# A change to a kernel

A Trainium2 kernel in Tile for eight cores. Each change is traced through the code before it is run; then its result is given, and at the end why.

## The inputs

From the reference program:

~~~python
kernel_name = 'mk_seq_preln_d1_jaxref_r4_345135'
~~~

The reference program's inputs, by name, type and shape, before any split over the cores:

~~~text
L0_attn_x: bfloat16 [1, 2048, 512]
L0_attn_ln1_g: bfloat16 [512]
L0_attn_ln1_b: bfloat16 [512]
L0_attn_ln2_g: bfloat16 [512]
L0_attn_ln2_b: bfloat16 [512]
L0_attn_tm_g: bfloat16 [512]
L0_attn_tm_b: bfloat16 [512]
L0_attn_time_decay: bfloat16 [512]
L0_attn_time_first: bfloat16 [512]
L0_attn_Wk: bfloat16 [512, 512]
L0_attn_Wv: bfloat16 [512, 512]
L0_attn_Wr: bfloat16 [512, 512]
L0_attn_Wo: bfloat16 [512, 512]
L0_attn_bo: bfloat16 [512]
L0_attn_cm_g: bfloat16 [512]
L0_attn_cm_b: bfloat16 [512]
L0_attn_Wck: bfloat16 [512, 2048]
L0_attn_Wcv: bfloat16 [2048, 512]
L0_attn_Wcr: bfloat16 [512, 512]
L0_ffn_gate_w: bfloat16 [512, 32]
L0_ffn_e_bias: bfloat16 [32]
L0_ffn_Wu: bfloat16 [32, 512, 256]
L0_ffn_Wd: bfloat16 [32, 256, 512]
L0_ffn_Wsu: bfloat16 [512, 1024]
L0_ffn_Wsd: bfloat16 [1024, 512]
~~~

## The kernel

This version passes the check below.

~~~python
import concourse.bass as bass
import concourse.tile as tile
from concourse import mybir
from concourse.replica_groups import get_cc_xor_peer_info
BF = mybir.dt.bfloat16
F32 = mybir.dt.float32
I32 = mybir.dt.int32
U32 = mybir.dt.uint32
AF = mybir.ActivationFunctionType
OP = mybir.AluOpType
AX = mybir.AxisListType
GROUPS = [list(range(8))]
def input_shard_spec():
    return {"L0_attn_x": (None, ("core_a", "core_b", "hbm"), None)}
def kernel(tc, ins, outs):
    nc = tc.nc
    ins = {k.replace("L0_attn_", "").replace("L0_ffn_", ""): v for k, v in ins.items()}
    out = outs[0]
    with tc.sbuf_pool(name="wts", bufs=1) as W, tc.sbuf_pool(name="act", bufs=1) as A, tc.sbuf_pool(
        name="exp", bufs=9
    ) as E, tc.sbuf_pool(name="tmp", bufs=2) as M, tc.psum_pool(name="ps", bufs=1) as PS, tc.tile_pool(name="hop", bufs=1, space=bass.MemoryType.DRAM) as D:
        ET = mybir.EngineType
        with tc.manual_schedule(engines={ET.PE, ET.DVE, ET.Activation, ET.Pool}):
            def gate(ins_list, after):
                for d in ins_list:
                    tc.add_manual_dep(
                        d.ins,
                        after.ins.name,
                        mybir.DependencyInfo(mybir.DependencyClass.Sync, mybir.DependencyReason.DATA),
                        reason="keep the DMA queues short around an exchange",
                    )
            x = A.tile([128, 2, 512], BF, name="x")
            xsrc = ins["x"][0].rearrange("(p t) n -> p t n", t=2)
            vb = W.tile([128, 6, 4], BF, name="vb")
            vec = W.tile([128, 4, 4], F32, name="vec")
            vecc = W.tile([128, 2, 4], F32, name="vecc")
            vec_names = ["time_decay", "tm_g", "tm_b", "time_first", "cm_g", "cm_b"]
            def bvec(name, eng, n=512):
                v = W.tile([128, n], BF, name="b_" + name)
                return v, eng.dma_start(out=v[:], in_=ins[name][None, :].broadcast_to([128, n]))
            def wload(name, kk, n, pat="(p k) n -> p k n", pieces=1):
                w = W.tile([128, kk, n], BF, name="w_" + name)
                src = ins[name].rearrange(pat, k=kk)
                ds = []
                for i in range(pieces):
                    s = slice(i * kk // pieces, (i + 1) * kk // pieces)
                    ds.append(nc.sync.dma_start(out=w[:, s, :], in_=src[:, s, :]))
                return w, ds
            nc.sync.dma_start(out=x[:, 0, :], in_=xsrc[:, 0, :])
            for i in range(6):
                nc.scalar.dma_start(out=vb[:, i, :], in_=ins[vec_names[i]].rearrange("(p k) -> p k", k=4))
            nc.sync.dma_start(out=x[:, 1, :], in_=xsrc[:, 1, :])
            g1, _ = bvec("ln1_g", nc.sync)
            b1, _ = bvec("ln1_b", nc.sync)
            wv, _ = wload("Wv", 4, 512)
            wr, _ = wload("Wr", 4, 512)
            wo, _ = wload("Wo", 4, 512)
            mhalf = W.tile([128, 1], F32, name="mhalf")
            nc.vector.memset(mhalf[:], -0.5)
            tab = W.tile([128, 1], F32, name="tab")
            nc.scalar.activation(out=tab[:], in_=mhalf[:], func=AF.Exp)
            bo = W.tile([128, 512], BF, name="bo")
            nc.vector.memset(bo[:], 0.0)
            nc.sync.dma_start(out=bo[0:1, :], in_=ins["bo"][None, :])
            g2, _ = bvec("ln2_g", nc.sync)
            b2, _ = bvec("ln2_b", nc.sync)
            wcr, _ = wload("Wcr", 4, 512)
            wck, d_ck = wload("Wck", 4, 2048, pieces=2)
            wcv, d_cv = wload("Wcv", 16, 512, pat="(k p) n -> p k n", pieces=2)
            gw, d_gw = wload("gate_w", 4, 32)
            ebias, d_eb = bvec("e_bias", nc.sync, 32)
            wsu, d_su = wload("Wsu", 4, 1024)
            wsd, d_sd = wload("Wsd", 8, 512, pat="(k p) n -> p k n")
            gate2 = d_ck[1:] + d_cv + d_gw + [d_eb] + d_su + d_sd
            warm = W.tile([128, 512], BF, name="warm")
            nc.vector.memset(warm[:], 0.0)
            ones = W.tile([128, 128], BF, name="ones")
            nc.vector.memset(ones[:], 1.0)
            hal1 = A.tile([128, 9, 4], F32, name="hal1")
            hal2 = A.tile([128, 9, 4], F32, name="hal2")
            nc.vector.memset(hal1[:], 0.0)
            nc.vector.memset(hal2[:], 0.0)
            vev = A.tile([128, 8, 8], F32, name="vev")
            pid = nc.vector.partition_id()
            tl_i = W.tile([128, 256], I32, name="tl_i")
            nc.gpsimd.iota(tl_i[:], pattern=[[-1, 2], [-2, 128]], base=255, channel_multiplier=0)
            cf_i = W.tile([128, 8], I32, name="cf_i")
            nc.gpsimd.iota(cf_i[:], pattern=[[-256, 8]], base=7 * 256, channel_multiplier=0)
            ident = W.tile([128, 128], F32, name="ident")
            nc.gpsimd.memset(ident[:], 0.0)
            nc.gpsimd.affine_select(
                out=ident[:], in_=ident[:], compare_op=OP.not_equal, fill=1.0, base=0, pattern=[[-1, 128]], channel_multiplier=1
            )
            iot_i = W.tile([128, 32], I32, name="iot_i")
            nc.gpsimd.iota(iot_i[:], pattern=[[1, 32]], base=0, channel_multiplier=0)
            iot = W.tile([128, 32], F32, name="iot")
            nc.gpsimd.tensor_copy(out=iot[:], in_=iot_i[:])
            identb = W.tile([128, 128], BF, name="identb")
            nc.gpsimd.tensor_copy(out=identb[:], in_=ident[:])
            def late_consts():
                nc.gpsimd.tensor_copy(out=vecc[:], in_=vb[:, 4:6, :])
                tri = W.tile([128, 128], BF, name="tri")
                nc.gpsimd.memset(tri[:], 1.0)
                nc.gpsimd.affine_select(
                    out=tri[:], in_=tri[:], compare_op=OP.is_ge, fill=0.0, base=0, pattern=[[1, 128]], channel_multiplier=-1
                )
                io_i = W.tile([128, 256], I32, name="tl_i")
                nc.gpsimd.iota(io_i[:], pattern=[[1, 256]], base=1, channel_multiplier=0)
                slots = W.tile([128, 256], BF, name="slots")
                nc.gpsimd.tensor_copy(out=slots[:], in_=io_i[:])
                return tri, slots
            wps = PS.tile([128, 512], F32, name="acc0")
            def keep_warm(n, dst=None):
                for i in range(n):
                    nc.tensor.matmul(wps[:] if dst is None else dst[i % len(dst)], warm[:, 0:128], warm[:], start=True, stop=True)
            init_y = [PS.tile([128, 512], F32, name=f"yT{i}") for i in range(2)]
            init_c = PS.tile([128, 512], F32, name="cbb")
            def stats(src, eps, nm):
                st = M.tile([128, 6], F32, name="st" + nm)
                mv = M.tile([128, 2], F32, name="mv" + nm)
                nc.vector.bn_stats(out=st[:], in_=src)
                nc.vector.bn_aggr(out=mv[:], in_=st[:])
                n = len(eps)
                ve = M.tile([128, n], F32, name="ve" + nm)
                rs = M.tile([128, n], F32, name="rs" + nm)
                for i, (sc, ep) in enumerate(eps):
                    nc.vector.tensor_scalar(
                        out=ve[:, i : i + 1], in0=mv[:, 1:2], scalar1=sc, scalar2=ep, op0=OP.mult, op1=OP.add
                    )
                nc.gpsimd.tensor_tensor(out=rs[:], in0=ve[:], in1=mhalf[:].broadcast_to([128, n]), op=OP.pow)
                return mv, rs
            def normalize(dst, src, mv, rs):
                nc.vector.tensor_scalar(out=dst, in0=src, scalar1=mv[:, 0:1], scalar2=rs, op0=OP.subtract, op1=OP.mult)
            def transpose(src, wide):
                ps = [
                    PS.tile([128, 2, 128], F32, name=f"yT{i}") if wide else PS.tile([128, 2, 128], F32, name="mm", bufs=3)
                    for i in range(2)
                ]
                tp = [ps[k // 2][:, k % 2, :] for k in range(4)]
                for k in range(4):
                    nc.tensor.transpose(tp[k], src[:, k::4], ident[:])
                return ps, tp
            def affine_cols(dst, src, g, b):
                for k in range(4):
                    if k < 2:
                        nc.scalar.activation(
                            out=dst[:, k, :], in_=src[k], func=AF.Identity, scale=g[:, k : k + 1], bias=b[:, k : k + 1]
                        )
                    else:
                        nc.vector.tensor_scalar(
                            out=dst[:, k, :], in0=src[k], scalar1=g[:, k : k + 1], scalar2=b[:, k : k + 1], op0=OP.mult, op1=OP.add
                        )
            def broadcast(dst, src):
                with tc.collective(replica_groups=GROUPS, shared_outs=[dst], sems=1) as cc:
                    (recv,) = cc.sems
                    inc = cc.remote_dma_broadcast_einops(dst, src, remote_sem=recv, repeat="R p f -> S p R f")
                    cc.wait_inc(recv, inc, acquire=[dst])
            def alternate(*gens):
                gens = list(gens)
                while gens:
                    for g in list(gens):
                        try:
                            next(g)
                        except StopIteration:
                            gens.remove(g)
            a = [A.tile([128, 512], F32, name=f"a{t}") for t in range(2)]
            xlnT = [A.tile([128, 4, 132], F32, name=f"xlnT{t}") for t in range(2)]
            xhi = [A.tile([128, 4, 128], BF, name=f"xhi{t}") for t in range(2)]
            xlo = [A.tile([128, 4, 128], BF, name=f"xlo{t}") for t in range(2)]
            last1 = A.tile([128, 4], F32, name="last1")
            td, tmg, tmb, tf = [vec[:, i, :] for i in range(4)]
            cmg, cmb = vecc[:, 0, :], vecc[:, 1, :]
            decT = W.tile([128, 4, 256], F32, name="decT")
            fac = W.tile([128, 8, 4], F32, name="fac")
            omtf = W.tile([128, 4], F32, name="omtf")
            st0 = [None, None]
            def ln1(t):
                mv, rs = st0[t] = stats(x[:, t, :], [(1.0 + 1e-12, 1e-17), (1.0, 1e-5)], "0")
                yield
                t0 = M.tile([128, 512], F32, name="af")
                nc.vector.scalar_tensor_tensor(
                    out=t0[:], in0=x[:, t, :], scalar=mv[:, 0:1], in1=g1[:], op0=OP.subtract, op1=OP.mult
                )
                if t == 1:
                    nc.gpsimd.tensor_copy(out=vec[:, 0, :], in_=vb[:, 0, :])
                    nc.gpsimd.tensor_copy(out=vec[:, 1:4, :], in_=vb[:, 1:4, :])
                    nc.gpsimd.tensor_scalar(out=omtf[:], in0=tf, scalar1=-1.0, scalar2=1.0, op0=OP.mult, op1=OP.add)
                    for h in range(4):
                        nc.scalar.activation(out=decT[:, h, :], in_=tl_i[:], func=AF.Exp, scale=td[:, h : h + 1])
                    for h in range(4):
                        nc.scalar.activation(out=fac[:, :, h], in_=cf_i[:], func=AF.Exp, scale=td[:, h : h + 1])
                yield
                x1 = M.tile([128, 512], F32, name="big")
                nc.vector.scalar_tensor_tensor(out=x1[:], in0=t0[:], scalar=rs[:, 0:1], in1=b1[:], op0=OP.mult, op1=OP.add)
                mv1, rs1 = stats(x1[:], [(1.0, 1e-12)], "1")
                yield
                xn = M.tile([128, 512], F32, name="xn")
                normalize(xn[:], x1[:], mv1, rs1[:])
                _, tp = transpose(xn, t == 1)
                keep_warm(2)
                yield
                affine_cols(xlnT[t][:, :, 1:129], tp, tmg, tmb)
                if t == 1:
                    nc.vector.tensor_copy(out=last1[:], in_=xlnT[1][:, :, 128])
                nc.vector.tensor_copy(out=xhi[t][:], in_=xlnT[t][:, :, 1:129])
                nc.vector.tensor_sub(out=xlo[t][:], in0=xlnT[t][:, :, 1:129], in1=xhi[t][:])
            keep_warm(2, [y_[:] for y_ in init_y])
            keep_warm(1, [init_c[:]])
            keep_warm(25)
            alternate(ln1(0), ln1(1))
            broadcast(hal1[:, 1:9, :], last1[:])
            def mm_tok(ps, hi, lo, w, off=0):
                n = 0
                for src in (hi, lo):
                    for k in range(4):
                        nc.tensor.matmul(ps[:], src[:, k, off : off + 128], w[:, k, :], start=n == 0, stop=n == 7)
                        n += 1
            mhi = [A.tile([128, 4, 128], BF, name=f"mhi{t}") for t in range(2)]
            mlo = [A.tile([128, 4, 128], BF, name=f"mlo{t}") for t in range(2)]
            r = [A.tile([128, 512], F32, name=f"r{t}") for t in range(2)]
            vpart = A.tile([128, 2, 4], F32, name="vpart")
            def mix_self(t):
                mt = A.tile([128, 4, 128], F32, name=f"hgT{t}")
                m = [mt[:, k, :] for k in range(4)]
                for k in range(4):
                    nc.scalar.activation(out=m[k], in_=xlnT[t][:, k, 1:129], func=AF.Copy, scale=tf[:, k : k + 1])
                return m
            def mix(t, m):
                mixT = M.tile([128, 4, 128], F32, name="mixT")
                prev = xlnT[0][:, :, 1:129] if t == 1 else xlnT[1][:, :, 0:128]
                for k in range(4):
                    nc.vector.scalar_tensor_tensor(
                        out=mixT[:, k, :], in0=prev[:, k, :], scalar=omtf[:, k : k + 1], in1=m[k], op0=OP.mult, op1=OP.add
                    )
                nc.scalar.activation(out=mhi[t][:], in_=mixT[:], func=AF.Copy)
                return mixT
            def mixlo(t, mixT):
                nc.vector.tensor_sub(out=mlo[t][:], in0=mixT[:], in1=mhi[t][:])
            def vmm(t):
                ps = PS.tile([128, 4, 128], F32, name="mm", bufs=3)
                for h in range(4):
                    n = 0
                    for src in (xhi[t], xlo[t]):
                        for k in range(4):
                            nc.tensor.matmul(ps[:, h, :], wv[:, k, h::4], src[:, k, :], start=n == 0, stop=n == 7)
                            n += 1
                return ps
            def vred(t, ps):
                for h in range(4):
                    junk = M.tile([128, 128], F32, name="junk")
                    nc.vector.scalar_tensor_tensor(
                        out=junk[:],
                        in0=ps[:, h, :],
                        scalar=1.0,
                        in1=decT[:, h, t * 128 : (t + 1) * 128],
                        op0=OP.mult,
                        op1=OP.mult,
                        accum_out=vpart[:, t, h : h + 1],
                    )
            def rmm(t):
                ps = PS.tile([128, 512], F32, name="mm", bufs=3)
                mm_tok(ps, mhi[t], mlo[t], wr)
                return ps
            def rsig(t, ps):
                nc.scalar.activation(out=r[t][:], in_=ps[:], func=AF.Sigmoid)
            vps0 = vmm(0)
            vps1 = vmm(1)
            mself1 = mix_self(1)
            mself0 = mix_self(0)
            vred(0, vps0)
            m1 = mix(1, mself1)
            vred(1, vps1)
            broadcast(vev[:], vpart[:].rearrange("p t h -> p (t h)"))
            tri, slots = late_consts()
            mixlo(1, m1)
            keep_warm(2)
            r1ps = rmm(1)
            nc.vector.tensor_copy(out=xlnT[1][:, :, 0], in_=hal1[:, bass.ds(pid, 1), :].rearrange("p o k -> p (o k)"))
            m0 = mix(0, mself0)
            mixlo(0, m0)
            rsig(1, r1ps)
            keep_warm(2)
            vo = PS.tile([128, 512], F32, name="yT0")
            nc.tensor.matmul(vo[:], ones[:], bo[:], start=True, stop=False)
            r0ps = rmm(0)
            rsig(0, r0ps)
            for t in range(2):
                nc.gpsimd.tensor_scalar(
                    out=a[t][:], in0=x[:, t, :], scalar1=st0[t][0][:, 0:1], scalar2=st0[t][1][:, 1:2], op0=OP.subtract, op1=OP.mult
                )
            vsc = A.tile([128, 8, 2, 4], F32, name="vsc")
            vev4 = vev[:].rearrange("p c (t h) -> p c t h", t=2)
            g_vev = nc.vector.tensor_mul(out=vsc[:], in0=vev4, in1=fac[:, :, None, :].broadcast_to([128, 8, 2, 4]))
            gate(gate2, g_vev)
            vmix = A.tile([128, 4], F32, name="vmix")
            nc.vector.tensor_reduce(out=vmix[:], in_=vsc[:].rearrange("p c t h -> p h (c t)"), op=OP.add, axis=AX.X)
            vB = A.tile([128, 2, 4], BF, name="vB")
            nc.vector.tensor_copy(out=vB[:, 0], in_=vmix[:])
            nc.vector.tensor_sub(out=vB[:, 1], in0=vmix[:], in1=vB[:, 0])
            for j in range(2):
                for h in range(4):
                    nc.tensor.matmul(
                        vo[:], vB[:, j, h : h + 1].broadcast_to([128, 128]), wo[:, h, :], start=False, stop=j == 1 and h == 3
                    )
            xx2 = x2 = [A.tile([128, 512], F32, name=f"x2{t}") for t in range(2)]
            chi = [A.tile([128, 4, 132], BF, name=f"chi{t}") for t in range(2)]
            clo = [A.tile([128, 4, 132], BF, name=f"clo{t}") for t in range(2)]
            rc = [A.tile([128, 512], F32, name=f"r{t}") for t in range(2)]
            khi = [A.tile([128, 16, 128], BF, name=f"khi{t}") for t in range(2)]
            klo = [A.tile([128, 16, 128], BF, name=f"klo{t}") for t in range(2)]
            last2 = A.tile([128, 4], F32, name="last2")
            def rcmm(t):
                ps = PS.tile([128, 512], F32, name="mm", bufs=3)
                mm_tok(ps, chi[t], clo[t], wcr, off=2)
                nc.scalar.activation(out=rc[t][:], in_=ps[:], func=AF.Sigmoid)
            def ln2(t):
                nc.vector.tensor_mul(out=r[t][:], in0=r[t][:], in1=vo[:])
                if t == 1:
                    yield
                nc.vector.tensor_add(out=x2[t][:], in0=r[t][:], in1=a[t][:])
                yield
                mv2, rs2 = stats(x2[t][:], [(1.0, 1e-12)], "2")
                yield
                t0 = M.tile([128, 512], F32, name="af")
                nc.vector.scalar_tensor_tensor(
                    out=t0[:], in0=x2[t][:], scalar=mv2[:, 0:1], in1=g2[:], op0=OP.subtract, op1=OP.mult
                )
                c1 = M.tile([128, 512], F32, name="big")
                nc.vector.scalar_tensor_tensor(out=c1[:], in0=t0[:], scalar=rs2[:], in1=b2[:], op0=OP.mult, op1=OP.add)
                mv3, rs3 = stats(c1[:], [(1.0, 1e-12)], "3")
                yield
                cn = M.tile([128, 512], F32, name="xn")
                normalize(cn[:], c1[:], mv3, rs3[:])
                if t == 1:
                    yield
                _, tp = transpose(cn, t == 1)
                if t == 0:
                    keep_warm(2)
                yield
                xcT = M.tile([128, 4, 128], F32, name="mixT")
                affine_cols(xcT, tp, cmg, cmb)
                if t == 1:
                    nc.vector.tensor_copy(out=last2[:], in_=xcT[:, :, 127])
                nc.vector.tensor_copy(out=chi[t][:, :, 2:130], in_=xcT[:])
                nc.vector.tensor_sub(out=clo[t][:, :, 2:130], in0=xcT[:], in1=chi[t][:, :, 2:130])
                yield
            def kcmm(src, off):
                for ig in range(4):
                    ps = PS.tile([128, 512], F32, name="mm", bufs=3)
                    for j in range(4):
                        ii = ig * 4 + j
                        n = 0
                        for s in (chi[src], clo[src]):
                            for k in range(4):
                                nc.tensor.matmul(
                                    ps[:, j * 128 : (j + 1) * 128],
                                    wck[:, k, ii * 128 : (ii + 1) * 128],
                                    s[:, k, off : off + 128],
                                    start=n == 0,
                                    stop=n == 7,
                                )
                                n += 1
                    rl = M.tile([128, 512], F32, name="af")
                    nc.scalar.activation(out=rl[:], in_=ps[:], func=AF.Relu)
                    sq = M.tile([128, 512], F32, name="big")
                    nc.vector.tensor_mul(out=sq[:], in0=rl[:], in1=rl[:])
                    sl = slice(ig * 4, ig * 4 + 4)
                    sq4 = sq[:].rearrange("p (i t) -> p i t", i=4)
                    nc.scalar.activation(out=khi[src][:, sl, :], in_=sq4, func=AF.Copy)
                    nc.vector.tensor_sub(out=klo[src][:, sl, :], in0=sq4, in1=khi[src][:, sl, :])
                    yield
            def vcmm(src, nm, part, ps=None, n=8):
                if ps is None:
                    ps = PS.tile([128, 512], F32, name=nm)
                for ii in range(part * n, part * n + n):
                    for s, kk in enumerate((khi[src], klo[src])):
                        nc.tensor.matmul(ps[:], kk[:, ii, :], wcv[:, ii, :], start=ii == 0 and s == 0, stop=ii == 15 and s == 1)
                return ps
            keep_warm(28)
            l0, l1 = ln2(0), ln2(1)
            for step in (l0, l0, l0, l1, l0, l1, l1, l0):
                next(step)
            rcmm(0)
            next(l1)
            next(l1)
            k0 = kcmm(0, 2)
            next(k0)
            next(k0)
            next(l1)
            next(l1)
            for t in range(2):
                nc.gpsimd.tensor_add(out=xx2[t][:], in0=x2[t][:], in1=x[:, t, :])
            broadcast(hal2[:, 1:9, :], last2[:])
            hsel = A.tile([128, 4], F32, name="hsel")
            g_hal2 = nc.gpsimd.tensor_copy(out=hal2[:, 0, :], in_=hal2[:, 0, :])
            next(k0)
            next(k0)
            rcmm(1)
            vc1 = vcmm(0, "acc1", 0)
            nc.vector.tensor_copy(out=hsel[:], in_=hal2[:, bass.ds(pid, 1), :].rearrange("p o k -> p (o k)"))
            nc.vector.tensor_copy(out=chi[1][:, :, 1], in_=hsel[:])
            nc.vector.tensor_sub(out=clo[1][:, :, 1], in0=hsel[:], in1=chi[1][:, :, 1])
            vcmm(0, "acc1", 1, vc1)
            X1 = [A.tile([128, 512], F32, name=f"a{t}") for t in range(2)]
            hhi = A.tile([128, 4, 2, 128], BF, name="hhi")
            hlo = A.tile([128, 4, 2, 128], BF, name="hlo")
            hb_y = W.tile([128, 4, 512], BF, name="decT")
            hb = hb_y[:, 0:2, :]
            ysb = hb_y[:, 2:4, :].rearrange("p a (b c) -> p (a b) c", b=2)
            S = A.tile([128, 2, 4, 256], BF, name="khi0")
            ST = A.tile([128, 4, 4, 128], BF, name="klo0")
            hgT = [A.tile([128, 4, 256], BF, name=f"hgT{i}") for i in range(2)]
            scb = A.tile([128, 4, 128], BF, name="xlo0")
            nc.gpsimd.memset(scb[:], 0.0)
            cbg = A.tile([128, 4, 512], BF, name="khi1")[:, :, 0:256]
            memb = A.tile([128, 2, 4], BF, name="memb")
            cnt_i = A.tile([128, 4], I32, name="cnt_i")
            def topk_eq(src, kk, n, nm):
                mx = M.tile([128, 8], F32, name="mx8" + nm)
                ix = M.tile([128, 8], U32, name="ix8" + nm)
                eq = M.tile([128, kk, n], F32, name="eq" + nm)
                nc.vector.max(out=mx[:], in_=src)
                nc.vector.max_index(out=ix[:], in_max=mx[:], in_values=src)
                nc.vector.tensor_tensor(
                    out=eq[:],
                    in0=iot_i[:, None, :n].broadcast_to([128, kk, n]),
                    in1=ix[:, :kk, None].broadcast_to([128, kk, n]),
                    op=OP.is_equal,
                )
                return eq
            banks = []
            turns = [0]
            def bank():
                turns[0] += 1
                return banks[turns[0] % 4]
            def fresh():
                return PS.tile([128, 512], F32, name="mm", bufs=3)
            def moe_in(t, vc):
                nc.vector.tensor_mul(out=rc[t][:], in0=rc[t][:], in1=vc[:])
                nc.vector.tensor_add(out=X1[t][:], in0=rc[t][:], in1=xx2[t][:])
                mv4, rs4 = stats(X1[t][:], [(1.0, 1e-5)], "4")
                hn = M.tile([128, 512], F32, name="xn")
                normalize(hn[:], X1[t][:], mv4, rs4[:])
                yield
                if t == 1:
                    tpa = PS.tile([128, 4, 128], F32, name="yT0")[:]
                else:
                    tpa = bank()[:].rearrange("p (a b) -> p a b", a=4)
                for k in range(4):
                    nc.tensor.transpose(tpa[:, k, :], hn[:, k::4], ident[:])
                yield
                nc.scalar.activation(out=hhi[:, :, t, :], in_=tpa, func=AF.Copy)
                nc.vector.tensor_sub(out=hlo[:, :, t, :], in0=tpa, in1=hhi[:, :, t, :])
                nc.scalar.activation(out=hb[:, t, :], in_=hn[:], func=AF.Copy)
                yield
                lg = bank() if t == 0 else PS.tile([128, 512], F32, name="cbb")
                n = 0
                for src in (hhi, hlo):
                    for k in range(4):
                        nc.tensor.matmul(lg[:, 0:32], src[:, k, t, :], gw[:, k, :], start=n == 0, stop=n == 7)
                        n += 1
                sc = M.tile([128, 32], F32, name="sc")
                nc.scalar.activation(out=sc[:], in_=lg[:, 0:32], func=AF.Sigmoid)
                sfc = M.tile([128, 32], F32, name="sfc")
                nc.vector.tensor_add(out=sfc[:], in0=sc[:], in1=ebias[:])
                m8 = M.tile([128, 4, 8], F32, name="m8")
                gs = M.tile([128, 8], F32, name="gs")
                nc.vector.memset(gs[:], -3.0e38)
                for g in range(4):
                    nc.vector.max(out=m8[:, g, :], in_=sfc[:, g * 8 : (g + 1) * 8])
                nc.vector.tensor_add(out=gs[:, 0:4], in0=m8[:, :, 0], in1=m8[:, :, 1])
                eqg = topk_eq(gs[:], 2, 4, "g")
                gm = M.tile([128, 4], F32, name="gm")
                nc.vector.tensor_add(out=gm[:], in0=eqg[:, 0, :], in1=eqg[:, 1, :])
                ms = M.tile([128, 32], F32, name="ms")
                nc.vector.tensor_mul(
                    out=ms[:].rearrange("p (g e) -> p g e", g=4),
                    in0=sfc[:].rearrange("p (g e) -> p g e", g=4),
                    in1=gm[:, :, None].broadcast_to([128, 4, 8]),
                )
                eqe = topk_eq(ms[:], 4, 32, "e")
                sel = M.tile([128, 32], F32, name="sel")
                nc.vector.tensor_reduce(out=sel[:], in_=eqe[:].rearrange("p j e -> p e j"), op=OP.add, axis=AX.X)
                nc.vector.tensor_reduce(
                    out=memb[:, t, :], in_=sel[:].rearrange("p (g e) -> p g e", g=4), op=OP.max, axis=AX.X
                )
                yield
                rk = bank() if t == 0 else PS.tile([128, 512], F32, name="cbb")
                nc.tensor.matmul(rk[:, 0:4], tri[:], memb[:, t, :], start=True, stop=t == 1)
                if t == 0:
                    nc.tensor.matmul(rk[:, 0:4], ones[:], memb[:, 1, :], start=False, stop=True)
                    for u in (1, 0):
                        nc.tensor.matmul(rk[:, 4:8], ones[:], memb[:, u, :], start=u == 1, stop=u == 0)
                wsel = M.tile([128, 32], F32, name="wsel")
                wsum = M.tile([128, 1], F32, name="wsum")
                nc.vector.scalar_tensor_tensor(
                    out=wsel[:], in0=sel[:], scalar=1.0, in1=sc[:], op0=OP.mult, op1=OP.mult, accum_out=wsum[:]
                )
                pos = M.tile([128, 4], F32, name="pos")
                nc.vector.tensor_mul(out=pos[:], in0=rk[:, 0:4], in1=memb[:, t, :])
                if t == 0:
                    nc.vector.tensor_scalar(out=cnt_i[:], in0=rk[:, 4:8], scalar1=1.0, scalar2=None, op0=OP.max)
                nc.vector.tensor_scalar(out=wsum[:], in0=wsum[:], scalar1=1e-20, scalar2=None, op0=OP.add)
                for g in range(4):
                    if g == 1:
                        winv = M.tile([128, 1], F32, name="winv")
                        nc.vector.reciprocal(out=winv[:], in_=wsum[:])
                    if g == 2:
                        nc.vector.tensor_scalar(
                            out=scb[:, t, 0:32], in0=wsel[:], scalar1=winv[:], scalar2=2.5, op0=OP.mult, op1=OP.mult
                        )
                    nc.vector.tensor_scalar(
                        out=S[:, t, g, :], in0=slots[:], scalar1=pos[:, g : g + 1], scalar2=None, op0=OP.is_equal
                    )
            sact = [A.tile([128, 8, 128], BF, name=f"sact{t}") for t in range(2)]
            def shared_up(t, new_bank):
                for ig in range(2):
                    ps = new_bank()
                    for j in range(4):
                        ii = ig * 4 + j
                        for k in range(4):
                            nc.tensor.matmul(
                                ps[:, j * 128 : (j + 1) * 128],
                                wsu[:, k, ii * 128 : (ii + 1) * 128],
                                hhi[:, k, t, :],
                                start=k == 0,
                                stop=k == 3,
                            )
                    rl = M.tile([128, 512], BF, name="rle")
                    nc.scalar.activation(out=rl[:], in_=ps[:], func=AF.Relu)
                    nc.vector.tensor_mul(
                        out=sact[t][:, ig * 4 : ig * 4 + 4, :].rearrange("p i t -> p (i t)"), in0=rl[:], in1=rl[:]
                    )
            acc = [None, None]
            def shared_down(t):
                acc[t] = PS.tile([128, 512], F32, name=f"acc{t}")
                for ii in range(8):
                    nc.tensor.matmul(acc[t][:], sact[t][:, ii, :], wsd[:, ii, :], start=ii == 0, stop=False)
            m1 = moe_in(1, vc1)
            k1 = kcmm(1, 1)
            next(m1)
            next(k1)
            next(k1)
            next(m1)
            next(k1)
            next(k1)
            vc0 = vcmm(1, "acc0", 0, n=4)
            next(m1)
            next(m1)
            vcmm(1, "acc0", 1, vc0, n=4)
            vcmm(1, "acc0", 2, vc0, n=4)
            next(m1, None)
            shared_up(1, fresh)
            vcmm(1, "acc0", 3, vc0, n=4)
            banks += [PS.tile([128, 512], F32, name="mm", bufs=3) for _ in range(3)] + [PS.tile([128, 512], F32, name="cbb")]
            yT = [PS.tile([128, 2, 256], F32, name=f"yT{i}") for i in range(2)]
            m0 = moe_in(0, vc0)
            next(m0)
            shared_down(1)
            keep_warm(6, [b_[:] for b_ in banks] + [y_[:].rearrange("p a b -> p (a b)") for y_ in yT])
            next(m0)
            keep_warm(2, [yT[0][:].rearrange("p a b -> p (a b)")])
            next(m0)
            next(m0)
            shared_up(0, bank)
            keep_warm(6, [yT[0][:].rearrange("p a b -> p (a b)")])
            next(m0, None)
            def eload(e):
                wu = E.tile([128, 4, 256], BF, name="wu")
                wd = E.tile([128, 2, 512], BF, name="wd")
                d1 = nc.sync.dma_start(out=wu[:], in_=ins["Wu"][e].rearrange("(p k) i -> p k i", k=4))
                d2 = nc.sync.dma_start(out=wd[:], in_=ins["Wd"][e].rearrange("(k p) n -> p k n", p=128))
                if e < 9:
                    gate([d1, d2], g_hal2)
                return wu, wd
            def gather(g):
                for half in range(2):
                    ps = bank()[:].rearrange("p (a b) -> p a b", a=2)
                    for kk in range(2):
                        for t in (1, 0):
                            o_, i_ = ps[:, kk, :], S[:, t, g, :]
                            if g:
                                o_, i_ = shaped(o_, g), shaped(i_, g)
                            nc.tensor.matmul(o_, hb[:, t, half * 2 + kk :: 4], i_, start=t == 1, stop=t == 0)
                    dst = hgT[g % 2][:, half * 2 : half * 2 + 2, :]
                    if half == 0:
                        nc.scalar.activation(out=dst, in_=ps, func=AF.Copy)
                    else:
                        nc.vector.tensor_copy(out=dst, in_=ps)
            def gather_cb(g):
                ps = bank()[:, 0:256]
                for t in (1, 0):
                    o_, i_ = (shaped(ps, g), shaped(S[:, t, g, :], g)) if g else (ps, S[:, t, g, :])
                    nc.tensor.matmul(o_, scb[:, t, :], i_, start=t == 1, stop=t == 0)
                nc.scalar.activation(out=cbg[:, g, :], in_=ps, func=AF.Copy)
            cbB = W.tile([128, 4, 8, 256], BF, name="w_Wcv")
            def spread_dma(g):
                hop = D.tile([8, 256], BF, name=f"hop{g}")
                nc.gpsimd.dma_start(out=hop[:], in_=cbg[8 * g : 8 * g + 8, g, :])
                nc.gpsimd.dma_start(out=cbB[:, g, :, :], in_=hop[:][None, :, :].broadcast_to([128, 8, 256]))
            def turn(g):
                ps = bank()[:].rearrange("p (a b) -> p a b", a=4)
                for st in range(2):
                    for t in range(2):
                        nc.tensor.matmul(
                            ps[:, st * 2 + t, :], S[:, t, g, st * 128 : (st + 1) * 128], identb[:], start=True, stop=True
                        )
                nc.scalar.activation(out=ST[:, g, :, :], in_=ps, func=AF.Copy)
            def shaped(ap, g):
                return ap.shape_from_register(nc.tensor.shape_register(g))
            def spread(g, e):
                ps = bank()[:].rearrange("p (a b) -> p a b", a=2)
                for i in range(2):
                    nc.tensor.matmul(
                        shaped(ps[:, i, :], g),
                        identb[:, e + i : e + i + 1].broadcast_to([128, 128]),
                        shaped(cbg[:, g, :], g),
                        start=True,
                        stop=True,
                    )
                w = M.tile([128, 2, 256], BF, name="cbp", bufs=3)
                nc.scalar.activation(out=w[:], in_=ps, func=AF.Copy)
                return w
            def eup(g, e, wu, w):
                ps = bank()[:].rearrange("p (a b) -> p a b", a=2)
                for j in range(2):
                    for k in range(4):
                        nc.tensor.matmul(
                            shaped(ps[:, j, :], g),
                            wu[:, k, j * 128 : (j + 1) * 128],
                            shaped(hgT[g % 2][:, k, :], g),
                            start=k == 0,
                            stop=k == 3,
                        )
                rl = M.tile([128, 2, 256], BF, name="rle")
                nc.scalar.activation(out=rl[:], in_=ps, func=AF.Relu)
                ae = M.tile([128, 2, 256], BF, name="ae", bufs=4)
                t1 = M.tile([128, 2, 256], BF, name="t1e")
                nc.vector.tensor_mul(out=t1[:], in0=rl[:], in1=w[:, None, :].broadcast_to([128, 2, 256]))
                nc.vector.tensor_mul(out=ae[:], in0=t1[:], in1=rl[:])
                return ae
            def edown(g, e, wd, ae):
                for ob in range(4):
                    for j in range(2):
                        nc.tensor.matmul(
                            shaped(yT[ob // 2][:, ob % 2, :], g),
                            wd[:, j, ob * 128 : (ob + 1) * 128],
                            shaped(ae[:, j, :], g),
                            start=e % 8 == 0 and j == 0 and ob % 2 == 0,
                            stop=e % 8 == 7 and j == 1 and ob % 2 == 1,
                        )
            yb = [None, None]
            def leave(g):
                nc.scalar.activation(out=ysb[:, 0:2, :], in_=yT[0][:], func=AF.Copy)
                nc.vector.tensor_copy(out=ysb[:, 2:4, :], in_=yT[1][:])
            def turn_y(g):
                for st in range(2):
                    ps = bank()
                    for ob in range(4):
                        nc.tensor.matmul(
                            ps[:, ob * 128 : (ob + 1) * 128],
                            ysb[:, ob, st * 128 : (st + 1) * 128],
                            identb[:],
                            start=True,
                            stop=True,
                        )
                    yb[st] = M.tile([128, 512], BF, name="yb")
                    if st == 0:
                        nc.vector.tensor_copy(out=yb[st][:], in_=ps[:])
                    else:
                        nc.scalar.activation(out=yb[st][:], in_=ps, func=AF.Copy)
            def combine(g):
                for t in (1, 0):
                    for st in range(2):
                        nc.tensor.matmul(
                            acc[t][:], ST[:, g, st * 2 + t, :], yb[st][:], start=False, stop=g == 3 and st == 1
                        )
            gather(0)
            gather_cb(0)
            shared_down(0)
            for g in range(4):
                n_g = nc.tensor.value_load(cnt_i[0:1, g : g + 1], min_val=1, max_val=256)
                nc.tensor.move_shape([nc.tensor.shape_register(g)], [[(1, n_g)]])
            pend = []
            later = {}
            wts = {0: spread(0, 0)}
            for i in range(32 + 4):
                g, e = i // 8, i
                if pend and (len(pend) > 2 or i >= 32):
                    q = pend.pop(0)
                    edown(*q)
                    if q[1] % 8 == 7:
                        leave(q[0])
                        later[i + 1] = [lambda g_=q[0]: turn_y(g_)]
                        later[i + 2] = [lambda g_=q[0]: combine(g_)]
                if i < 32:
                    wu, wd = eload(e)
                    w = wts[e // 2][:, e % 2, :] if g == 0 else cbB[:, g, e % 8, :]
                    pend.append((g, e, wd, eup(g, e, wu, w)))
                    if e % 2 == 0 and e < 6:
                        wts[e // 2 + 1] = spread(0, e + 2)
                    if e < 6 and e % 2 == 1:
                        gather_cb(e // 2 + 1)
                        spread_dma(e // 2 + 1)
                if e % 8 == 3 and g < 4:
                    turn(g)
                if e % 8 == 5 and g < 3:
                    gather(g + 1)
                for f in later.pop(i, []):
                    f()
            for i in sorted(later):
                for f in later[i]:
                    f()
            om = A.tile([128, 2, 512], BF, name="x")
            osrc = out[0].rearrange("(r p t) n -> p r t n", r=8, t=2)
            oall = W.tile([128, 2, 8, 512], BF, name="w_Wck")
            nc.gpsimd.memset(oall[:], 0.0)
            for t in (1, 0):
                nc.vector.tensor_add(out=om[:, t, :], in0=acc[t][:], in1=X1[t][:])
            with tc.collective(replica_groups=GROUPS, shared_outs=[oall[:]], sems=2) as cc:
                for arm in tc.SwitchCoreId([ET.Pool]):
                    rank = arm.logical % 8
                    base = arm.logical - rank
                    to_first = [get_cc_xor_peer_info(base + r, r, node_id_4=arm.node_id_4) for r in range(1, 8)]
                    if not rank:
                        cc.wait_entry_barrier(synchronizes=[])
                    for t in (1, 0):
                        if rank:
                            peer = to_first[rank - 1]
                            cc.remote_dma(
                                oall[:, t, rank, :],
                                om[:, t, :],
                                remote_sem=cc.sems[t],
                                pid=peer.peer_pid,
                                routing_id=peer.peer_routing_id,
                                dma_engine_mask=peer.peer_dma_mask,
                            )
                        else:
                            cc.wait_inc(
                                cc.sems[t], sum(p.peer_dma_mask.bit_count() for p in to_first), acquire=[oall[:, t]]
                            )
            for t in (1, 0):
                nc.scalar.dma_start(out=osrc[:, 0, t, :], in_=om[:, t, :])
                nc.sync.dma_start(out=osrc[:, 1:8, t, :], in_=oall[:, t, 1:8, :])
~~~

## The check

Each version is built for the chip and then run in the instruction-level simulator with its race detector on. The run must end, and the outputs must be finite and agree with the reference within bounds. A version can fail by a data race, a semaphore race, a deadlock, NaN or inf, wrong values, a read of memory that it has not written, or a refusal by the build. The simulator fills memory that was never written with NaN and refuses most reads of bytes that still belong to an earlier tile. Tile gives a tile its slot at its first write; tiles of one tag take their slots in the order in which the code first writes them, while other ready work may be reordered; a deadlock over slots is found when the kernel is built. The race detector takes semaphore waits and drains, with what follows from them, as order. Queue order serves between TensorE's matmuls and transposes, except in the row-tile case below; on another engine it does not order a compute instruction's write after an earlier compute instruction's read, whatever the distance. It also counts as data races, when nothing orders them, two engines on one PSUM bank and 32-partition quadrant, reads included; two matmuls from different row tiles of one tiling mode into one bank and quadrant; and two Pool instructions in which different Q7 cores both read or both write the same 16 partitions, the cores being counted from each operand's start partition. A wait on an engine's compute instruction covers its earlier compute instructions. Most reads of SBUF or PSUM bytes last written under another tensor's name are refused, padding included.

## Change 1, to the kernel above

~~~diff
--- before.py
+++ after.py
@@ -608,6 +608,8 @@
                 nc.scalar.activation(out=ST[:, g, :, :], in_=ps, func=AF.Copy)
             def shaped(ap, g):
                 return ap.shape_from_register(nc.tensor.shape_register(g))
+            def pair(ap, g):
+                return ap.shape_from_register(nc.scalar.shape_register(g))
             def spread(g, e):
                 ps = bank()[:].rearrange("p (a b) -> p a b", a=2)
                 for i in range(2):
@@ -632,8 +634,8 @@
                             start=k == 0,
                             stop=k == 3,
                         )
-                rl = M.tile([128, 2, 256], BF, name="rle")
-                nc.scalar.activation(out=rl[:], in_=ps, func=AF.Relu)
+                rl = rls[e % 2]
+                nc.scalar.activation(out=pair(rl[:], g), in_=pair(ps, g), func=AF.Relu)
                 ae = M.tile([128, 2, 256], BF, name="ae", bufs=4)
                 t1 = M.tile([128, 2, 256], BF, name="t1e")
                 nc.vector.tensor_mul(out=t1[:], in0=rl[:], in1=w[:, None, :].broadcast_to([128, 2, 256]))
@@ -681,6 +683,12 @@
             for g in range(4):
                 n_g = nc.tensor.value_load(cnt_i[0:1, g : g + 1], min_val=1, max_val=256)
                 nc.tensor.move_shape([nc.tensor.shape_register(g)], [[(1, n_g)]])
+            rls = [M.tile([128, 2, 256], BF, name="rle") for _ in range(2)]
+            for rl_ in rls:
+                nc.gpsimd.memset(rl_[:], 0.0)
+            for g in range(4):
+                n_g = nc.scalar.value_load(cnt_i[0:1, g : g + 1], min_val=1, max_val=256)
+                nc.scalar.move_shape([nc.scalar.shape_register(g)], [[(1, n_g), (256, 2)]])
             pend = []
             later = {}
             wts = {0: spread(0, 0)}
~~~

### Trace

1. Hunks in order.
 - A helper `pair(ap, g)` is added, giving an operand its free shape from ScalarE shape register `g`.
 - In `eup`, the per-call tile `rl = M.tile(... name="rle")` becomes `rls[e % 2]`, and the Relu takes `pair(rl[:], g)` and `pair(ps, g)`.
 - After TensorE's shape loads, two `rle` tiles are made and cleared by `nc.gpsimd.memset`. Four ScalarE `value_load`/`move_shape` pairs then read `cnt_i` and set `[(1, n_g), (256, 2)]`.

2. Names and slots. `eup` and `pair` are closures, and `rls` is bound before the loop first calls `eup`. Pool `M` has `bufs=2`, so tag `rle` has two slots of 512 × 2 = 1024 bytes. `shared_up(1)` and `shared_up(0)` each use two `rle` tiles, and each tile's last reader is the `tensor_mul` into `sact`. Could the two held tiles starve a later request? The only other source of `rle` tiles was the line in `eup`, now removed. Each memset needs only a VectorE read issued earlier, and no earlier instruction needs a memset. There is no cycle over slots.

3. Shape arithmetic. `ps` is a whole bank viewed as [128, 2, 256] fp32, with free steps 256 and 1. `rl` is [128, 2, 256] bf16 with the same element steps. Does one register suit both dtypes? Steps count elements, so the walk is offsets 0..n_g−1 and 256..256+n_g−1 in both. At n_g = 256 the last offset is 511, inside the 512 fp32 values of the bank and the tile. If the pair list were read outermost first, both sides would be walked in the same other order, so each element would still meet its own place.

4. Register source. `cnt_i` is written by VectorE in `moe_in(0, vc0)`, finished by `next(m0, None)` before the loads. Its values are counts clamped below at 1 and at most 256 for 256 tokens. ScalarE reads the same int32 words under the same name as TensorE, and Tile puts the wait on the VectorE write. Registers 0 to 3 are set once each, so no later `move_shape` can change one under a queued Relu.

5. First trip, g = 0, e = 0. Both matmul groups write n_0 columns in each half of `ps`. The Relu reads exactly those and writes the same columns of `rls[0]`. VectorE then executes `t1 = rl * w` over all 256 columns. Who wrote columns n_0..255 of `rl`? The Pool memset, under the new tile's name, over the full [128, 2, 256]. They read as zero, not NaN. ScalarE's write follows the memset by Tile's wait, and VectorE waits on ScalarE, so the memset is ordered transitively.

6. Middle trip, e = 10, g = 1. `rls[0]` was last used at e = 8. Its readers are `t1` and `ae = t1 * rl`, both VectorE. Is ScalarE's overwrite ordered after the second read? The same tile is accessed, so Tile records that write-after-read and emits a semaphore wait; queue order is not relied on. At e = 8 itself, columns beyond n_1 may hold finite Relu values from e = 6. They reach `t1` and `ae`, yet `edown` reads `shaped(ae[:, j, :], g)`, only n_1 columns. The stale part does not enter `yT`.

7. Last trip, e = 31. `rls[1]` is overwritten after e = 29's VectorE reads. `pend` delays `edown`, but that uses `ae` with its four buffers, not `rl`. Holding only two `rl` tiles therefore adds the same wait that two rotating slots gave.

8. PSUM. Could the narrower read leave a bank conflict? Tile tracks two engines on a bank, and the Trainium skill's PSUM page asks for guarding by bank and quadrant rather than address. The next user of the bank still waits for this Relu. ScalarE may read fp32 PSUM and write bf16 SBUF, so the operand memories are legal.

9. Pool neighbours. The memsets write different tiles, starting at partition 0 like the earlier Pool writes. Pool never reads `rl`. GpSimd touches only SBUF here. `spread_dma` afterwards touches `cbg` and `cbB`, not these slots.

10. What remains is whether the builder takes a two-dimensional register shape on an activation. The Trainium skill does not say, and no printed line rejects it. The riskiest access is VectorE's full-width read of `rl`; the full `nc.gpsimd.memset(rl_[:], 0.0)` closes it for initialisation, and `shaped(ae[:, j, :], g)` closes it for values. The forecast is a pass.

Verdict before the run: it passes the check (chance of passing: 75 in 100).

### Result

The version passed the check.

## Why change 1 passed

A near version read memory that it had not written, or went out of bounds:

~~~text
concourse.bass_interp.WorkerFailure: Worker process crashed during simulation: 1 (exit code 1), 2 (exit code 1), 3 (exit code 1), 4 (exit code 1), 5 (exit code 1), 6 (exit code 1), 7 (exit code 1), 8 (exit code 1)
Worker 1 raised RuntimeError: Attempt to read data for sbuf tensor rle_1444 (id: 218) accessed memory that's potentially conflicting with
- rle_1247 (line 529, id: 208)
(The other workers' errors are in this exception's `raised`, and on stderr.)
~~~

From that version to this one:

~~~diff
--- before.py
+++ after.py
@@ -635,5 +635,5 @@
                             stop=k == 3,
                         )
-                rl = M.tile([128, 2, 256], BF, name="rle")
+                rl = rls[e % 2]
                 nc.scalar.activation(out=pair(rl[:], g), in_=pair(ps, g), func=AF.Relu)
                 ae = M.tile([128, 2, 256], BF, name="ae", bufs=4)
@@ -684,4 +684,7 @@
                 n_g = nc.tensor.value_load(cnt_i[0:1, g : g + 1], min_val=1, max_val=256)
                 nc.tensor.move_shape([nc.tensor.shape_register(g)], [[(1, n_g)]])
+            rls = [M.tile([128, 2, 256], BF, name="rle") for _ in range(2)]
+            for rl_ in rls:
+                nc.gpsimd.memset(rl_[:], 0.0)
             for g in range(4):
                 n_g = nc.scalar.value_load(cnt_i[0:1, g : g + 1], min_val=1, max_val=256)
~~~

The easiest place to break is VectorE's full-width read after a narrowed write. `nc.scalar.activation(out=pair(rl[:], g), in_=pair(ps, g), func=AF.Relu)` writes only n_g columns of each half, while `t1` and `ae` still read all 2 × 256 columns of `rl`.

The near version made a new `rle` tile in every `eup`, so the columns past n_g had no write under that tile's name. Its run stopped on exactly such a read: `rle_1444` met bytes of `rle_1247`. The earlier tile is likely one of those in `shared_up`, which uses the same tag; the message does not name the reading instruction. The rule is the check's: most reads of SBUF or PSUM bytes last written under another tensor's name are refused.

Here `rls` holds two tiles for the whole expert loop, and `nc.gpsimd.memset(rl_[:], 0.0)` writes every column under the final names before the first Relu. Later trips reuse those names, so a column past n_g holds zero or a finite older Relu value. Such values reach `t1` and `ae` but not `yT`, because `edown` reads `shaped(ae[:, j, :], g)`.

Reusing the tiles is ordered by Tile, which tracks the write after the two VectorE reads.

On a chip. No chip run of this version is shown, and a pass in the simulator leaves that open.

The trace in hindsight. The forecast was right. Step 5 decided it, by asking who wrote columns n_0..255 and finding the memset, with step 6 showing that stale columns do not pass `edown`. In the steps, none is false. The doubt in step 10, whether the builder takes a two-dimensional register shape on an activation, is settled: the version built and ran. That step rested on unknown builder behaviour and rightly did not count it as a fault.

To carry over. When a producer's write is narrowed by a register shape but its reader stays full width, check that every remaining column was written under the same tile name, and that the last consumer drops the stale ones.
